# A change to a kernel

A Trainium2 kernel in raw Bass. Each change is traced through the code before it is run; then its result is given, and at the end why.

## The inputs

From the reference program:

~~~python
kernel_name = 'mk_adj_ffn_d1_adj_r2_368e29'
~~~

The reference program's inputs, by name, type and shape:

~~~text
x: float32 [2048, 256]
adj: int32 [2048, 2048]
L0_gnn_W_self: float32 [256, 256]
L0_gnn_b_self: float32 [256]
L0_gnn_W_nb: float32 [256, 256]
L0_gnn_b_nb: float32 [256]
L0_gnn_W_comb: float32 [512, 256]
L0_gnn_b_comb: float32 [256]
L0_ffn_gate_w: float32 [256, 8]
L0_ffn_gate_b: float32 [8]
L0_ffn_w1: float32 [8, 256, 1024]
L0_ffn_b1: float32 [8, 1024]
L0_ffn_w2: float32 [8, 1024, 256]
L0_ffn_b2: float32 [8, 256]
~~~

## The kernel

This version passes the check below. Parts that the changes do not touch are left out, as marked.

~~~python
from contextlib import ExitStack
import concourse.bass as bass
from concourse import mybir
F32 = mybir.dt.float32
F16 = mybir.dt.float16
BF16 = mybir.dt.bfloat16
I32 = mybir.dt.int32
U32 = mybir.dt.uint32
ALU = mybir.AluOpType
ACT = mybir.ActivationFunctionType
AX = mybir.AxisListType.X
RADD = bass.bass_isa.ReduceOp.add
AT = bass.IndirectOffsetOnAxis
P = 128
EPS = 1e-5
TOP_EXP = 15
def wait(eng, sem, value):
    if isinstance(value, int) and value <= 0:
        return
    eng.wait_ge(sem, value)
def gnn_moe_kernel(nc, x, adj, w_self, b_self, w_nb, b_nb, w_comb, b_comb,
                   gate_w, gate_b, w1, b1, w2, b2, out):
    N, D = x.shape
    E, _, I = w1.shape
    KD = D // P
    KI = I // P
    NT = N // P
    HJ = NT // 2
    SLOT_TILES = (2 * N + E * (P - 1)) // P
    BLOCKS = N // P
    ROW = D + 2
    assert NT == 2 * E and BLOCKS * E == P and KD == 2
    hrows = nc.dram_tensor("hrows", [N, ROW], F32, kind="Internal").ap()
    idtab = nc.dram_tensor("idtab", [P, P], I32, kind="Internal").ap()
    idtab_flat = idtab.rearrange("b (s a) -> (b s) a", a=1)
    with ExitStack() as ctx:
        def sb(name, shape, dt):
            return ctx.enter_context(nc.sbuf_tensor(name, shape, dt))
        def psum(name, shape, dt):
            return ctx.enter_context(nc.psum_tensor(name, shape, dt))
        def sem(name):
            return ctx.enter_context(nc.semaphore(name))
# ... lines 43 to 45 left out
        XH = sb("XH", [P, NT, D + 2], F16)
        XL = sb("XL", [P, NT, D], F16)
# ... lines 48 to 59 left out
        NB = E * KI + 2 * KD
# ... lines 61 to 69 left out
        ident_f = sb("ident_f", [P, P], F32)
        ident_b = sb("ident_b", [P, P], BF16)
        ident_h = sb("ident_h", [P, P], F16)
        before = sb("before", [P, P], BF16)
# ... lines 74 to 89 left out
        h32 = sb("h32", [P, D], F32)
        hT = sb("hT", [P, KD, P], F32)
        hrow = sb("hrow", [P, 2, ROW], F32)
# ... lines 93 to 110 left out
        ediff = sb("ediff", [P, 1], F32)
        eplus = sb("eplus", [P, 1], F32)
        gate0 = sb("gate0", [P, 1], F32)
# ... lines 114 to 147 left out
        tcol = sb("tcol", [P, 3], F32)
        blk_i = sb("blk_i", [P, 1], I32)
        expert_blk = sb("expert_blk", [P, E], F32)
        ids = sb("ids", [P, P], I32)
        tok_i = sb("tok_i", [P, 2, P], I32)
        tok_f = sb("tok_f", [P, 3, P], F32)
        beyond = sb("beyond", [P, P], F32)
        tile_src = sb("tile_src", [P, SLOT_TILES], I32)
        tile_dst = sb("tile_dst", [P, SLOT_TILES], I32)
        ids_now = sb("ids_now", [P, 2, 2], I32)
        src_now = sb("src_now", [P, 2], I32)
        dst_now = sb("dst_now", [P, 2], I32)
        tile_choice = sb("tile_choice", [P, SLOT_TILES], F32)
        tile_expert = sb("tile_expert", [1, SLOT_TILES], I32)
# ... lines 162 to 174 left out
        bank = [psum(f"bank{i}", [P, 512], F32) for i in range(8)]
# ... lines 176 to 212 left out
        s_hst = [sem(f"s_hst{u}") for u in range(2)]
        s_idst = [sem(f"s_idst{u}") for u in range(2)]
# ... lines 215 to 228 left out
        s_h = sem("s_h")
# ... lines 230 to 234 left out
        s_gate = sem("s_gate")
        s_shift = sem("s_shift")
        s_pexp = sem("s_pexp")
        s_vdiff = sem("s_vdiff")
        s_ediff = sem("s_ediff")
        s_meta = sem("s_meta")
        s_chosen = sem("s_chosen")
        s_rank = sem("s_rank")
        s_dest = sem("s_dest")
        s_hlo = sem("s_hlo")
        s_hhi = sem("s_hhi")
        s_sq = sem("s_sq")
        s_fro = sem("s_fro")
        s_scl = sem("s_scl")
        s_frc = sem("s_frc")
        s_scale = sem("s_scale")
        s_whi = sem("s_whi")
        s_wlo = sem("s_wlo")
        s_cnt = sem("s_cnt")
        s_tab = sem("s_tab")
        s_blk = sem("s_blk")
        s_ids = sem("s_ids")
        s_tokf = sem("s_tokf")
        s_tabT = sem("s_tabT")
        s_table = sem("s_table")
        s_prm = sem("s_prm")
        s_param = sem("s_param")
        s_b2 = sem("s_b2")
        s_xg = [sem(f"s_xg{u}") for u in range(2)]
        s_src = sem("s_src")
        s_idn = sem("s_idn")
        s_dst = sem("s_dst")
        s_xgT = sem("s_xgT")
        s_xgc = sem("s_xgc")
        s_wsel = sem("s_wsel")
# ... lines 270 to 285 left out
        def stage_w(u):
            return w_stage[:, u].rearrange("p (k i) -> p k i", k=KD if u == 0 else KI)
        def wsplit(u, e):
            if u == 0:
                hi, lo = W1H[:, e], W1L[:, e]
            else:
                hi, lo = W2S[:, e, :, 0:D], W2S[:, e, :, D:2 * D]
            return hi.rearrange("p a k i -> p (a k) i"), lo.rearrange("p a k i -> p (a k) i")
        ROUTE_LAST = NT + 1
        SLOT_LAST = NT + 2
        LAST = NT + 3
        def graph_steps(eng, step):
            for s in range(6):
                step(s, s % 2, s // 2)
            with eng.Fori(0, NT // 2 - 5) as q:
                for u in range(2):
                    step(q * 2 + (6 + u), u, q + 3)
            for s in range(NT - 4, LAST + 1):
                step(s, s % 2, s // 2)
        def is_step(s, lo, hi):
            return not isinstance(s, int) or lo <= s <= hi
        def slot_steps(eng, step, new_round=None, rounds=(SLOT_TILES - 3) // 4, end=SLOT_TILES):
            step(0, 0, 0)
            step(1, 1, 0)
            with eng.Fori(0, rounds) as q:
                if new_round:
                    new_round()
                for j in range(4):
                    step(q * 4 + (2 + j), j % 2, q * 2 + (1 + j // 2), j == 3)
            if new_round:
                new_round()
            for t in range(2 + 4 * rounds, end):
                step(t, t % 2, t // 2)
# ... lines 319 to 321 left out
        def _(sp):
# ... lines 323 to 333 left out
            def load_w(i, u, k):
                src = w1_t if u == 0 else w2_t
                e = k
                sp.dma_start(stage_w(u), src[bass.ds(e, 1)].rearrange("a p k i -> p (a k) i")).then_inc(s_w[u], 16)
            load_w(0, 0, 0)
            load_w(1, 1, 0)
            def step(s, u, k):
                if isinstance(s, int) and s == NT - 1:
                    sp.wait_ge(s_tr[1], NT)
                    sp.dma_start(b2_all, b2.rearrange("e d -> (e d)").partition_broadcast(P).rearrange("p (e d) -> p e d", e=E)).then_inc(s_b2, 16)
                if is_step(s, 0, NT - 1):
                    wait(sp, s_h, s - 1)
                    wait(sp, s_x1st[u], 16 * k)
                    sp.dma_start(x1[:, u], x_t[bass.ds(s, 1)].rearrange("t p d -> p (t d)")).then_inc(s_x[u], 16)
                if is_step(s, 1, NT - 2):
                    wait(sp, s_wlo, s)
                    load_w(s + 1, 1 - u, k + u)
                if is_step(s, 1, NT):
                    wait(sp, s_x1, s)
                    sp.dma_start(out_t[bass.ds(s - 1, 1)].rearrange("t p d -> p (t d)"), x1[:, 1 - u]).then_inc(s_x1st[1 - u], 16)
                if is_step(s, 2, ROUTE_LAST):
                    wait(sp, s_hlo, s - 1)
                    wait(sp, s_meta, s - 1)
                    sp.dma_start(hrows_t[bass.ds(s - 2, 1)].rearrange("t p d -> p (t d)"), hrow[:, u]).then_inc(s_hst[u], 16)
            graph_steps(sp, step)
            sp.wait_ge(s_whi, NT)
            sp.wait_ge(s_agg, NT)
            sp.wait_ge(s_table, 2)
            def step(t, u, k, last_of_round=False):
                e = sp.value_load(tile_expert[0:1, bass.ds(t, 1)], min_val=0, max_val=E - 1)
                wait(sp, s_mm1[1], t - 1)
                sp.dma_start(w1h_now[:, u], W1H[:, bass.ds(e, 1)].rearrange("p a k i -> p (a k) i")).then_inc(s_wnow[u], 16)
            slot_steps(sp, step)
        @block.gpsimd
        def _(pool):
            for t in (ident_f, ident_b, ident_h):
                pool.memset(t[:], 0.0).then_inc(s_gps, 1)
            pool.memset(before[:], 1.0).then_inc(s_gps, 1)
            pool.memset(zero_ids[:], 0).then_inc(s_gps, 1)
            pool.wait_ge(s_gps, 5)
            pool.dma_start(idtab, zero_ids[:]).then_inc(s_idz, 16)
            def load_adj(s, u):
                pool.dma_start(adj_rows[:, u], adj_t[bass.ds(s, 1)].rearrange("t p j -> p (t j)")).then_inc(s_adj[u], 16)
            load_adj(0, 0)
            load_adj(1, 1)
            for t in (ident_f, ident_b, ident_h):
                pool.affine_select(out=t[:], in_=t[:], compare_op=ALU.not_equal, fill=1.0, base=0,
                                   pattern=[[-1, P]], channel_multiplier=1).then_inc(s_const, 1)
# ... lines 382 to 386 left out
            pool.memset(minus_half[:], -0.5).then_inc(s_const, 1)
            pool.iota(iota_e[:], pattern=[[1, E]], base=0, channel_multiplier=0, allow_small_or_imprecise_dtypes=True).then_inc(s_const, 1)
            pool.iota(expert_base[:], pattern=[[N, E]], base=0, channel_multiplier=0, allow_small_or_imprecise_dtypes=True).then_inc(s_const, 1)
            pool.iota(expert_blk[:], pattern=[[BLOCKS, E]], base=0, channel_multiplier=0, allow_small_or_imprecise_dtypes=True).then_inc(s_const, 1)
            pool.iota(iota_p[:], pattern=[[0, 1]], base=0, channel_multiplier=1, allow_small_or_imprecise_dtypes=True).then_inc(s_const, 1)
            pool.iota(iota_f[:], pattern=[[1, P]], base=0, channel_multiplier=0, allow_small_or_imprecise_dtypes=True).then_inc(s_const, 1)
            pool.iota(slot_ids[:].rearrange("p (t c) -> p t c", c=2), pattern=[[2 * P, NT], [1, 2]], base=0, channel_multiplier=2).then_inc(s_const, 1)
            pool.wait_ge(s_const, 14)
            for g in range(4):
                part = slice(4 * g, 4 * g + 4)
                pool.wait_ge(s_lnv, g + 1)
                pool.tensor_tensor(ln_rs[:, part], ln_ve[:, part], minus_half[:, part], ALU.pow).then_inc(s_rstd, 1)
            pool.wait_ge(s_idz, 16)
            pool.wait_ge(s_tr[1], 1)
            load_adj(2, 0)
            pool.wait_ge(s_b1q, 2)
            pool.partition_all_reduce(b1fro[:], b1q[:], P, RADD).then_inc(s_b1f, 1)
            def step(s, u, k):
                if is_step(s, 4, LAST):
                    wait(pool, s_dest, s - 3)
                    pool.nop(nofuse=True)
                    pool.tensor_copy(ids_now[:, u], slot_ids[:, bass.ds((s - 4) * 2, 2)]).then_inc(s_idn, 1)
                    wait(pool, s_idn, s - 3)
                    pool.nop(nofuse=True)
                    for c in range(2):
                        pool.indirect_dma_start(out=idtab_flat, out_offset=AT(ap=dest_i[:, u, c:c + 1], axis=0),
                                                in_=ids_now[:, u, c:c + 1], in_offset=None).then_inc(s_idst[u], 16)
                if is_step(s, 2, ROUTE_LAST):
                    wait(pool, s_hst[u], 16 * (k - 1))
                    pool.nop(nofuse=True)
                    wait(pool, s_h, s - 1)
                    pool.nop(nofuse=True)
                    halves = hrow[:, u, 0:D].bitcast(F16)
                    pool.tensor_copy(halves[:, 0:D], h32[:]).then_inc(s_hhi, 1)
                    wait(pool, s_hhi, s - 1)
                    pool.nop(nofuse=True)
                    pool.tensor_tensor(halves[:, D:2 * D], h32[:], halves[:, 0:D], ALU.subtract).then_inc(s_hlo, 1)
                if is_step(s, 0, NT - 4):
                    wait(pool, s_tr[1], s + 2)
                    pool.nop(nofuse=True)
                    load_adj(s + 3, 1 - u)
                if is_step(s, 1, NT):
                    wait(pool, s_ve, s)
                    pool.nop(nofuse=True)
                    pool.tensor_tensor(rs2[:, 1 - u:2 - u], ve2[:, 1 - u:2 - u], minus_half[:, 0:1], ALU.pow).then_inc(s_pow, 1)
                    wait(pool, s_pow, s)
                    pool.nop(nofuse=True)
                    pool.tensor_scalar(nmr2[:, 1 - u:2 - u], rs2[:, 1 - u:2 - u], mv2[:, 1 - u, 0:1], -1.0, ALU.mult, ALU.mult).then_inc(s_rs, 1)
                if is_step(s, 0, NT - 1):
                    wait(pool, s_sq, s + 1)
                    pool.nop(nofuse=True)
                    pool.partition_all_reduce(fro_now[:, u:u + 1], ssq[:, u:u + 1], P, RADD).then_inc(s_fro, 1)
            graph_steps(pool, step)
            for u in range(2):
                pool.wait_ge(s_idst[u], 32 * (NT // 2))
            pool.wait_ge(s_blk, 1)
            pool.indirect_dma_start(out=ids[0:SLOT_TILES, :], out_offset=None, in_=idtab,
                                    in_offset=AT(ap=blk_i[0:SLOT_TILES, 0:1], axis=0)).then_inc(s_ids, 16)
            for u in range(2):
                pool.wait_ge(s_hst[u], 16 * (NT // 2))
                pool.wait_ge(s_x1st[u], 16 * (NT // 2))
            pool.wait_ge(s_table, 1)
            def gather(t, u):
                pool.tensor_copy(src_now[:, u:u + 1], tile_src[:, bass.ds(t, 1)]).then_inc(s_src, 1)
                wait(pool, s_src, t + 1)
                pool.nop(nofuse=True)
                pool.indirect_dma_start(out=xg[:, u], out_offset=None, in_=hrows,
                                        in_offset=AT(ap=src_now[:, u:u + 1], axis=0)).then_inc(s_xg[u], 16)
            def gather_next(t, u):
                wait(pool, s_wsel, t - 1)
                pool.nop(nofuse=True)
                wait(pool, s_xgT, t - 1)
                pool.nop(nofuse=True)
                gather(t, u)
            gather(0, 0)
            gather(1, 1)
            pool.wait_ge(s_table, 4)
            gather_next(2, 0)
            def scatter(t, u):
                pool.tensor_copy(dst_now[:, u:u + 1], tile_dst[:, bass.ds(t, 1)]).then_inc(s_dst, 1)
                wait(pool, s_dst, t + 1)
                pool.nop(nofuse=True)
                wait(pool, s_yg, t + 1)
                pool.nop(nofuse=True)
                wait(pool, s_add, 16 * t)
                pool.nop(nofuse=True)
                pool.indirect_dma_start(out=out, out_offset=AT(ap=dst_now[:, u:u + 1], axis=0),
                                        in_=yg[:, u], in_offset=None, bounds_check=N - 1, oob_is_err=False,
                                        compute_op=ALU.add).then_inc(s_add, 16)
            def step(t, u, k, last_of_round=False):
                if is_step(t, 0, SLOT_TILES - 4):
                    gather_next(t + 3, 1 - u)
                if is_step(t, 1, SLOT_TILES):
                    scatter(t - 1, 1 - u)
            slot_steps(pool, step, rounds=(SLOT_TILES - 7) // 4, end=SLOT_TILES + 1)
            pool.wait_ge(s_add, 16 * SLOT_TILES)
        @block.scalar
        def _(act):
            def high(g):
                act.wait_ge(s_xn, g + 1)
                act.activation(XH[:, 4 * g:4 * g + 4, 0:D], x0[:, 4 * g:4 * g + 4], ACT.Copy).then_inc(s_xh, 1)
            high(0)
            for i, (src, dst) in enumerate(((bank[2], selfT), (bank[3], nbT))):
                act.wait_ge(s_setT, i + 1)
                act.activation(dst, src[:].rearrange("p (k d) -> p k d", k=KD), ACT.Copy).then_inc(s_setTc, 1)
            for g in range(1, 4):
                high(g)
            for i, (src, dst) in enumerate(((bank[4], ws_prod), (bank[5], wn_prod))):
                act.wait_ge(s_setP, i + 1)
                act.activation(dst[:], src[:].rearrange("p (k d) -> p k d", k=KD), ACT.Copy).then_inc(s_setPc, 1)
            def step(s, u, k):
                if is_step(s, 1, NT):
                    wait(act, s_pre, s)
                    wait(act, s_rdeg, s)
                    wait(act, s_prec, s - 1)
                    act.activation(mean_nb[:], pre_ps[:, 0:D], ACT.Copy, scale=rdeg[:, 1 - u:2 - u]).then_inc(s_nb, 1)
                if is_step(s, 2, ROUTE_LAST):
                    wait(act, s_ht, s - 1)
                    wait(act, s_lg, s - 2)
                    act.activation(hT[:], hT_ps, ACT.Copy).then_inc(s_htc, 1)
                if is_step(s, 0, NT - 1):
                    wait(act, s_agg, s + 1)
                    wait(act, s_pre, s)
                    act.activation(cT[:], agg_ps[u][:].rearrange("p (k s) -> p k s", s=P), ACT.Copy).then_inc(s_ctc, 1)
                if is_step(s, 1, NT):
                    hi, _ = wsplit(1 - u, bass.ds(k if u else k - 1, 1))
                    wait(act, s_scale, s)
                    act.activation(hi, stage_w(1 - u), ACT.Copy,
                                   scale=w_scale[:, bass.ds(s - 1, 1)].bitcast(F32)).then_inc(s_whi, 1)
                if is_step(s, 2, ROUTE_LAST):
                    wait(act, s_shift, s - 1)
                    act.activation(pexp[:], lshift[:], ACT.Exp, accum_out=psum_e[:]).then_inc(s_pexp, 1)
                if is_step(s, 0, NT - 1):
                    junk, _ = wsplit(u, bass.ds(k, 1))
                    wait(act, s_w[u], 16 * (k + 1))
                    wait(act, s_frc, s - 1)
                    act.activation(junk, stage_w(u), ACT.Square, accum_out=ssq[:, u:u + 1]).then_inc(s_sq, 1)
                if is_step(s, 1, NT):
                    wait(act, s_rs, s)
                    wait(act, s_ht, s - 1)
                    wait(act, s_hlo, s - 1)
                    act.activation(h32[:], x1[:, 1 - u], ACT.Identity, bias=nmr2[:, 1 - u:2 - u], scale=rs2[:, 1 - u:2 - u]).then_inc(s_h, 1)
                if is_step(s, 2, ROUTE_LAST):
                    wait(act, s_vdiff, s - 1)
                    act.activation(ediff[:], vdiff[:], ACT.Exp).then_inc(s_ediff, 1)
            graph_steps(act, step)
            act.wait_ge(s_param, 1)
            act.wait_ge(s_wlo, NT)
            act.wait_ge(s_table, 2)
            def step(t, u, k, last_of_round=False):
                e = act.value_load(tile_expert[0:1, bass.ds(t, 1)], min_val=0, max_val=E - 1)
                for half in range(2):
                    wait(act, s_mm1[half], t + 1)
                    wait(act, s_hidl[half], t)
                    for c in range(4 * half, 4 * half + 4):
                        src = bank[1 + 2 * u + half][:, (c % 4) * P:(c % 4 + 1) * P]
                        ins = act.activation(act32[:, c], src, ACT.Relu, scale=scaleA[:, bass.ds(e, 1)],
                                             bias=biasA[:, bass.ds(e, 1), c:c + 1].rearrange("p a c -> p (a c)"))
                    ins.then_inc(s_act[half], 1)
            slot_steps(act, step)
        @block.vector
        def _(dve):
            def mask(s, u, half):
                wait(dve, s_tr[half], s + 1)
                wait(dve, s_agg, s - 1)
                dve.tensor_scalar(maskT[:, u, HJ * half:HJ * (half + 1)], mask_ps[half], 0.0, None,
                                  ALU.is_gt).then_inc(s_mask[half], 1)
            for g in range(7):
# ... lines 555 to 558 left out
                if 1 <= g < 5:
# ... lines 560 to 563 left out
                    dve.wait_ge(s_aggr, 4 * g)
                    dve.tensor_scalar(ln_ve[:, part], ln_mv[:, part, 1], EPS, None, ALU.add).then_inc(s_lnv, 1)
                if 2 <= g < 6:
                    dve.wait_ge(s_rstd, g - 1)
# ... lines 568 to 581 left out
            PIECES = 4
            PIECE = KD * I // PIECES
# ... lines 584 to 596 left out
            GATE = 11
            SLOT = 3
            LN = 2
# ... lines 600 to 602 left out
            for i in range(2 * KD):
                dve.tensor_scalar(bias_cols[:, i], ones_b[:], bT[:, E * KI + i:E * KI + i + 1], None, ALU.mult).then_inc(s_bcols, 1)
            dve.tensor_tensor(b1sq, bT[:, 0:E * KI], bT[:, 0:E * KI], ALU.mult).then_inc(s_b1s, 1)
            dve.wait_ge(s_b1s, 1)
            dve.tensor_reduce(b1q[:], b1sq.rearrange("p (e c) -> p e c", e=E), AX, ALU.add).then_inc(s_b1q, 1)
            def step(s, u, k):
                o = 1 - u
                if is_step(s, 1, NT):
                    col = bass.ds(s - 1, 1)
                    wait(dve, s_fro, s)
                    dve.tensor_scalar(half_exp[:, col], fro_now[:, o:o + 1].bitcast(I32), 24, None, ALU.logical_shift_right).then_inc(s_scl, 1)
                    dve.tensor_copy(fro[:, col], fro_now[:, o:o + 1]).then_inc(s_frc, 1)
                    wait(dve, s_scl, s)
                    dve.tensor_scalar(w_scale[:, col], half_exp[:, col], -float(2 ** 23), float((189 + TOP_EXP) * 2 ** 23),
                                      ALU.mult, ALU.add).then_inc(s_scale, 1)
                if isinstance(s, int) and s == 0:
                    mask(1, 1, 0)
                    mask(1, 1, 1)
                    dve.wait_ge(s_setP, 3)
                    dve.tensor_tensor(bias[:], bank[6][:, 0:D], bias[:], ALU.add).then_inc(s_bias, 1)
                low = (s - 1, o, k if u else k - 1) if is_step(s, 1, NT - 1) else None
                pieces = 0
                def low_pieces(n):
                    nonlocal pieces
                    for i in range(pieces, min(pieces + n, PIECES) if low else 0):
                        low_part(*low, i)
                        pieces = i + 1
# ... lines 630 to 633 left out
                if finishes:
                    wait(dve, s_nb, c + 1)
                    dve.tensor_tensor(pre[:], mean_nb[:], pre_ps[:, D:2 * D], ALU.add).then_inc(s_prec, 1)
                if finishes:
                    wait(dve, s_prec, c + 1)
                    wait(dve, s_x[o], 16 * (k + u))
                    dve.scalar_tensor_tensor(out=x1[:, o], in0=pre[:], scalar=0.0, in1=x1[:, o],
                                             op0=ALU.max, op1=ALU.add).then_inc(s_x1, 1)
                if finishes:
                    wait(dve, s_x1, c + 1)
# ... lines 644 to 649 left out
                if slots:
                    wait(dve, s_rank, s - 2)
                    dve.tensor_tensor(place[:], rank_ps, expert_base[:], ALU.add).then_inc(s_slot, 1)
                if routes:
                    dve.tensor_tensor(lg[:], lg_ps, gb[:], ALU.add).then_inc(s_lgc, 1)
                if finishes:
                    wait(dve, s_ln, f + 2)
                    dve.tensor_scalar(ve2[:, o:o + 1], mv2[:, o, 1:2], EPS, None, ALU.add).then_inc(s_ve, 1)
                if counts:
                    wait(dve, s_agg, s + 1)
                    wait(dve, s_nb, s - 1)
                    dve.tensor_scalar(deg[:, u:u + 1], deg_ps, 1.0, None, ALU.max).then_inc(s_deg, 1)
                if routes:
                    wait(dve, s_lgc, r + 1)
                    dve.tensor_reduce(lmax[:], lg[:], AX, ALU.max).then_inc(s_gate, 1)
                if counts:
                    wait(dve, s_deg, s + 1)
                    dve.reciprocal(rdeg[:, u:u + 1], deg[:, u:u + 1]).then_inc(s_rdeg, 1)
                if slots:
                    dve.tensor_tensor(chosen_sum[:], chosen_sum[:], chosen[:, o], ALU.add).then_inc(s_slot, 1)
                    wait(dve, s_slot, (s - 3) * SLOT + 2)
                    for c in range(2):
                        ins = dve.tensor_tensor_reduce(pjunk[:, c], place[:], pick[:, o, c], 1.0, 0.0, ALU.mult, ALU.add, dest[:, c:c + 1])
                    ins.then_inc(s_slot, 1)
                if routes:
                    wait(dve, s_gate, g + 1)
                    dve.tensor_scalar(lshift[:], lg[:], lmax[:], None, ALU.subtract).then_inc(s_shift, 1)
                if slots:
                    wait(dve, s_slot, (s - 3) * SLOT + 3)
                    wait(dve, s_idst[o], 32 * (k - 2 + u))
                    dve.tensor_copy(dest_i[:, o], dest[:]).then_inc(s_dest, 1)
                low_pieces(1)
                if routes:
                    wait(dve, s_pexp, r + 1)
                    dve.reciprocal(prec[:], psum_e[:]).then_inc(s_gate, 1)
                    low_pieces(1)
                    wait(dve, s_gate, g + 2)
                    dve.tensor_scalar(prob[:], pexp[:], prec[:], None, ALU.mult).then_inc(s_gate, 1)
                    low_pieces(1)
                    wait(dve, s_gate, g + 3)
                    dve.nop(nofuse=True)
                    dve.max(top[:], prob[:]).then_inc(s_gate, 1)
                    low_pieces(1)
                    wait(dve, s_gate, g + 4)
                    dve.tensor_tensor(vdiff[:], top[:, 1:2], top[:, 0:1], ALU.subtract).then_inc(s_vdiff, 1)
                    dve.max_index(top_i[:], top[:], prob[:]).then_inc(s_gate, 1)
                if is_step(s, 0, NT - 3):
                    mask(s + 2, u, 0)
                if routes:
                    wait(dve, s_gate, g + 5)
                    dve.tensor_copy(top_f[:], top_i[:, 0:2]).then_inc(s_gate, 1)
                    wait(dve, s_ediff, r + 1)
                    dve.tensor_scalar(eplus[:], ediff[:], 1.0, None, ALU.add).then_inc(s_gate, 1)
                if is_step(s, 0, NT - 3):
                    mask(s + 2, u, 1)
                if routes:
                    wait(dve, s_gate, g + 6)
                    for c in range(2):
                        dve.tensor_scalar(pick[:, u, c], iota_e[:], top_f[:, c:c + 1], None, ALU.is_equal).then_inc(s_gate, 1)
                    wait(dve, s_gate, g + 7)
                    dve.reciprocal(gate0[:], eplus[:]).then_inc(s_gate, 1)
                    wait(dve, s_gate, g + 9)
                    wait(dve, s_rank, r - 1)
                    dve.tensor_tensor(chosen[:, u], pick[:, u, 0], pick[:, u, 1], ALU.add).then_inc(s_chosen, 1)
                    wait(dve, s_gate, g + 10)
                    wait(dve, s_hst[u], 16 * (k - 1))
                    meta = hrow[:, u, D:ROW]
                    dve.tensor_copy(meta[:, 0:1], gate0[:]).then_inc(s_gate, 1)
                    dve.scalar_tensor_tensor(out=meta[:, 1:2], in0=ediff[:], scalar=-1.0, in1=gate0[:],
                                             op0=ALU.add, op1=ALU.mult).then_inc(s_meta, 1)
                low_pieces(PIECES)
            graph_steps(dve, step)
            dve.wait_ge(s_cnt, 1)
            n = 0
            def link(*group):
                nonlocal n
                for ins in group:
                    ins.then_inc(s_tab, 1)
                    n += 1
                dve.wait_ge(s_tab, n)
            link(dve.tensor_copy(cnt[:], cnt_ps))
            link(dve.tensor_scalar(cnt_i[:], cnt[:], float(P - 1), None, ALU.add))
            link(dve.tensor_scalar(tiles_i[:], cnt_i[:], 7, None, ALU.logical_shift_right))
            link(dve.tensor_copy(ntile[:], tiles_i[:]))
# ... lines 734 to 744 left out
            link(*[dve.tensor_tensor_reduce(tjunk[:, i], t[:], owns[:], 1.0, 0.0, ALU.mult, ALU.add, tcol[:, i:i + 1])
                   for i, t in enumerate((blk, left, iota_e))])
            dve.tensor_copy(blk_i[:], tcol[:, 0:1]).then_inc(s_blk, 1)
            dve.wait_ge(s_b1f, 1)
            m = 0
            def plink(ins):
                nonlocal m
                ins.then_inc(s_prm, 1)
                m += 1
                dve.wait_ge(s_prm, m)
            step_bits = float(2 ** 23)
            by_tensor = "p (e u) -> p e u"
            plink(dve.tensor_scalar(w_inv[:], half_exp[:], step_bits, float((65 - TOP_EXP) * 2 ** 23), ALU.mult, ALU.add))
            plink(dve.tensor_scalar(hq[:], b1fro[:], 2.0, None, ALU.mult))
            plink(dve.scalar_tensor_tensor(out=hq[:], in0=fro[:].rearrange(by_tensor, u=2)[:, :, 0], scalar=2.0 * D, in1=hq[:],
                                           op0=ALU.mult, op1=ALU.add))
            plink(dve.tensor_scalar(h_half[:], hq[:].bitcast(I32), 24, None, ALU.logical_shift_right))
            plink(dve.tensor_scalar(h_scale[:], h_half[:], -step_bits, float((189 + TOP_EXP) * 2 ** 23), ALU.mult, ALU.add))
            plink(dve.tensor_scalar(h_inv[:], h_half[:], step_bits, float((65 - TOP_EXP) * 2 ** 23), ALU.mult, ALU.add))
            inv = w_inv[:].bitcast(F32).rearrange(by_tensor, u=2)
            plink(dve.tensor_tensor(scaleA[:], h_scale[:].bitcast(F32), inv[:, :, 0], ALU.mult))
            plink(dve.tensor_tensor(scaleY[:], h_inv[:].bitcast(F32), inv[:, :, 1], ALU.mult))
            hs = h_scale[:].bitcast(F32)
            dve.tensor_tensor(biasA[:], b1T, hs.unsqueeze(2).to_broadcast([P, E, KI]), ALU.mult).then_inc(s_param, 1)
            R = SLOT_TILES
            link(dve.tensor_scalar(beyond[0:R, :], iota_f[0:R, :], tcol[0:R, 1:2], 2.0 * N, ALU.is_ge, ALU.mult))
            dve.wait_ge(s_ids, 16)
            link(dve.tensor_scalar(tok_i[0:R, 0], ids[0:R, :], 1, None, ALU.logical_shift_right),
                 dve.tensor_scalar(tok_i[0:R, 1], ids[0:R, :], 1, None, ALU.bitwise_and))
            link(dve.tensor_copy(tok_f[0:R, 0], tok_i[0:R, 0]),
                 dve.tensor_copy(tok_f[0:R, 2], tok_i[0:R, 1]))
            dve.tensor_tensor(tok_f[0:R, 1], tok_f[0:R, 0], beyond[0:R, :], ALU.add).then_inc(s_tokf, 1)
            dve.wait_ge(s_tabT, 1)
            dve.tensor_copy(tile_src[:], bank[4][:, 0:R]).then_inc(s_table, 1)
            dve.tensor_copy(tile_expert[:], bank[4][0:1, 192:192 + R]).then_inc(s_table, 1)
            dve.tensor_copy(tile_dst[:], bank[4][:, 64:64 + R]).then_inc(s_table, 1)
            dve.tensor_copy(tile_choice[:], bank[4][:, 128:128 + R]).then_inc(s_table, 1)
            dve.wait_ge(s_table, 4)
            for i in range(PIECES):
                low_part(NT - 1, 1, E - 1, i)
            dve.wait_ge(s_b2, 16)
            def rows_turned(t, u):
                wait(dve, s_xgT, t + 1)
                wait(dve, s_mm1[1], t - 1)
                dve.tensor_copy(xgT[:, u], bank[0][:, 0:2 * P].bitcast(F16).rearrange("p (j s) -> p j s", s=P)).then_inc(s_xgc, 1)
                meta = xg[:, u, D:ROW]
                dve.scalar_tensor_tensor(out=gate[:, bass.ds(t, 1)], in0=meta[:, 1:2], scalar=tile_choice[:, bass.ds(t, 1)],
                                         in1=meta[:, 0:1], op0=ALU.mult, op1=ALU.add).then_inc(s_wsel, 1)
            def rows_out(t, u):
                e = dve.value_load(tile_expert[0:1, bass.ds(t, 1)], min_val=0, max_val=E - 1)
                wait(dve, s_mm2, t + 1)
                wait(dve, s_yg, t)
                dve.scalar_tensor_tensor(out=y32, in0=bank[5 + u][:, D:2 * D], scalar=scaleY[:, bass.ds(e, 1)],
                                         in1=b2_all[:, bass.ds(e, 1)].rearrange("p a d -> p (a d)"),
                                         op0=ALU.mult, op1=ALU.add).then_inc(s_ylo, 1)
                wait(dve, s_ylo, t + 1)
                dve.scalar_tensor_tensor(out=y32, in0=bank[5 + u][:, 0:D], scalar=scaleY[:, bass.ds(e, 1)],
                                         in1=y32, op0=ALU.mult, op1=ALU.add).then_inc(s_y32, 1)
                wait(dve, s_y32, t + 1)
                wait(dve, s_wsel, t + 1)
                if not isinstance(t, int) or t >= 2:
                    wait(dve, s_add, (t - 1) * 16)
                dve.tensor_scalar(yg[:, u], y32, gate[:, bass.ds(t, 1)], None, ALU.mult).then_inc(s_yg, 1)
            rows_turned(0, 0)
            def step(t, u, k, last_of_round=False):
                for half in range(2):
                    part = slice(4 * half, 4 * half + 4)
                    wait(dve, s_act[half], t + 1)
                    wait(dve, s_mm2, t - 1)
                    dve.tensor_copy(hid_h[:, u, part], act32[:, part]).then_inc(s_hidh[half], 1)
                    wait(dve, s_hidh[half], t + 1)
                    dve.tensor_tensor(hid_l[:, u, part], act32[:, part], hid_h[:, u, part], ALU.subtract).then_inc(s_hidl[half], 1)
                    if half == 0 and is_step(t, 0, SLOT_TILES - 2):
                        rows_turned(t + 1, 1 - u)
                if not isinstance(t, int) or t >= 1:
                    rows_out(t - 1, 1 - u)
# ... lines 821 to 823 left out
        def _(pe):
            def transpose_rows(s, u, k):
                wait(pe, s_adj[u], 16 * (k + 1))
                for half in range(2):
                    wait(pe, s_mask[half], s)
                    for j in range(HJ):
                        at = (half * HJ + j) * P
                        ins = pe.transpose(mask_ps[half][:, j], adj_rows[:, u, at:at + P], ident_b[:])
                    ins.then_inc(s_tr[half], 1)
            def aggregate(s, u, half):
                for j in range(HJ * half, HJ * (half + 1)):
                    if isinstance(s, int) and s == 0 and j % 4 == 0:
                        pe.wait_ge(s_xl, j // 4 + 1)
                    for kd in range(KD):
                        cols = slice(kd * P, (kd + 1) * P)
                        pe.matmul(agg_ps[u][:, cols], XH[:, j, cols], maskT[:, u, j], start=(j == 0 and kd == 0), stop=False)
                        pe.matmul(agg_ps[u][:, cols], XL[:, j, cols], maskT[:, u, j], start=False, stop=(j == NT - 1 and kd == KD - 1))
# ... lines 841 to 850 left out
            for i, (src, dst) in enumerate(((selfT, bank[4]), (nbT, bank[5]))):
# ... lines 852 to 857 left out
                if i == 0:
                    pe.wait_ge(s_small, 96)
                    pe.transpose(bank[7][:, 0:NB], b_rows, ident_f[0:NB, 0:NB]).then_inc(s_b1T, 1)
            def bias_product():
                pe.wait_ge(s_bcols, 2 * KD)
                for i in range(2 * KD):
                    ins = pe.matmul(bank[6][:, 0:D], bias_cols[:, i], raw_comb[:, i], start=(i == 0), stop=(i == 2 * KD - 1))
                ins.then_inc(s_setP, 1)
                pe.wait_ge(s_setPc, 2)
                pe.wait_ge(s_bias, 1)
                pe.wait_ge(s_b1q, 1)
            def step(s, u, k):
                if is_step(s, 0, NT - 1):
                    wait(pe, s_mask[0], s + 1)
                    wait(pe, s_ctc, s - 1)
                    aggregate(s, u, 0)
                if is_step(s, 0, NT - 2):
                    transpose_rows(s + 1, 1 - u, k + u)
                if is_step(s, 0, NT - 1):
                    wait(pe, s_mask[1], s + 1)
                    aggregate(s, u, 1)
                if is_step(s, 1, NT):
                    wait(pe, s_ctc, s)
                    wait(pe, s_prec, s - 1)
                    for kd in range(KD):
                        pe.matmul(pre_ps[:, 0:D], cT[:, kd], wn_prod[:, kd], start=(kd == 0), stop=(kd == KD - 1))
                    for kd in range(KD):
                        pe.matmul(pre_ps[:, D:2 * D], cT[:, KD + kd], ws_prod[:, kd], start=(kd == 0), stop=False)
                    pe.matmul(pre_ps[:, D:2 * D], ident_f[:], bias[:], start=False, stop=True).then_inc(s_pre, 1)
                if is_step(s, 2, ROUTE_LAST):
                    wait(pe, s_h, s - 1)
                    wait(pe, s_htc, s - 2)
                    for kd in range(KD):
                        ins = pe.transpose(hT_ps[:, kd], h32[:, kd * P:(kd + 1) * P], ident_f[:])
                    ins.then_inc(s_ht, 1)
                if is_step(s, 0, NT - 1):
                    for kd in range(KD):
                        cols = slice(kd * P, (kd + 1) * P)
                        dst = agg_ps[u][:, D + kd * P:D + (kd + 1) * P]
                        pe.matmul(dst, XH[:, bass.ds(s, 1), cols].rearrange("p a d -> p (a d)"), ident_h[:], start=True, stop=False)
                        ins = pe.matmul(dst, XL[:, bass.ds(s, 1), cols].rearrange("p a d -> p (a d)"), ident_h[:], start=False, stop=True)
                    if isinstance(s, int) and s == 0:
                        pe.wait_ge(s_setPc, 1)
                    wait(pe, s_rdeg, s)
                    for j in range(NT):
                        ins = pe.matmul(deg_ps, maskT[:, u, j], XH[:, j, D:D + 1], start=(j == 0), stop=(j == NT - 1))
                    ins.then_inc(s_agg, 1)
                if isinstance(s, int) and s == 0:
                    bias_product()
                if is_step(s, 3, SLOT_LAST):
                    wait(pe, s_chosen, s - 2)
                    wait(pe, s_dest, s - 3)
                    wait(pe, s_lgc, s - 2)
                    pe.matmul(rank_ps, before[:], chosen[:, 1 - u], start=True, stop=False)
                    pe.matmul(rank_ps, ones_b[:], chosen_sum[:], start=False, stop=True).then_inc(s_rank, 1)
                if is_step(s, 2, ROUTE_LAST):
                    wait(pe, s_htc, s - 1)
                    wait(pe, s_lgc, s - 2)
                    for kd in range(KD):
                        ins = pe.matmul(lg_ps, hT[:, kd], gw[:, kd], start=(kd == 0), stop=(kd == KD - 1))
                    ins.then_inc(s_lg, 1)
            graph_steps(pe, step)
            pe.wait_ge(s_dest, NT)
            pe.matmul(cnt_ps, ones_b[:], chosen_sum[:], start=True, stop=True).then_inc(s_cnt, 1)
            pe.wait_ge(s_tokf, 1)
            R = SLOT_TILES
            for i in range(3):
                pe.transpose(bank[4][:, 64 * i:64 * i + R], tok_f[0:R, i], ident_f[0:R, 0:R])
            pe.transpose(bank[4][0:1, 192:192 + R], tcol[0:R, 2:3], ident_f[0:R, 0:R]).then_inc(s_tabT, 1)
            def turn_rows(t, u, k):
                wait(pe, s_xg[u], 16 * (k + 1))
                for j in range(4):
                    ins = pe.transpose(bank[0][:, 64 * j:64 * (j + 1)].bitcast(F16), xg[:, u, j * 64:(j + 1) * 64].bitcast(F16), ident_h[:])
                ins.then_inc(s_xgT, 1)
            def expert_of(t):
                return pe.value_load(tile_expert[0:1, bass.ds(t, 1)], min_val=0, max_val=E - 1)
            def up(e, t, u, c):
                if c == 0:
                    wait(pe, s_xgc, t + 1)
                dst = bank[1 + 2 * u + c // 4][:, (c % 4) * P:(c % 4 + 1) * P]
                for kd in range(KD):
# ... lines 939 to 943 left out
                    ins = pe.matmul(dst, lo, xgT[:, u, kd], start=False, stop=(kd == KD - 1))
                if c % 4 == 3:
                    ins.then_inc(s_mm1[c // 4], 1)
            def down(e, t, u, c):
                if c % 4 == 0:
                    wait(pe, s_hidl[c // 4], t + 1)
                both = W2S[:, bass.ds(e, 1), c].rearrange("p a d -> p (a d)")
                hi = W2S[:, bass.ds(e, 1), c, 0:D].rearrange("p a d -> p (a d)")
                pe.matmul(bank[5 + u][:], hid_h[:, u, c], both, start=(c == 0), stop=False)
                ins = pe.matmul(bank[5 + u][:, 0:D], hid_l[:, u, c], hi, start=False, stop=(c == KI - 1))
                if c == KI - 1:
                    ins.then_inc(s_mm2, 1)
            pe.wait_ge(s_table, 2)
            turn_rows(0, 0, 0)
            pe.wait_ge(s_wlo, NT)
            pe.wait_ge(s_wnow[0], 16)
            e_last = e_next = None
            def new_round():
                nonlocal e_last, e_next
                e_last = e_next = None
            def step(t, u, k, last_of_round=False):
                nonlocal e_last, e_next
                e_now = expert_of(t) if e_next is None else e_next
                if e_last is None and is_step(t, 1, SLOT_TILES):
                    e_last = expert_of(t - 1)
                for c in range(KI):
                    if c == KI - 1 and is_step(t, 0, SLOT_TILES - 2):
                        wait(pe, s_wnow[1 - u], 16 * (k + u + 1))
                    up(e_now, t, u, c)
                    if is_step(t, 1, SLOT_TILES):
                        down(e_last, t - 1, 1 - u, c)
                    if c == 3 and is_step(t, 0, SLOT_TILES - 2):
                        turn_rows(t + 1, 1 - u, k + u)
                    if c == 5:
                        e_next = expert_of(t + 1) if is_step(t, 0, SLOT_TILES - 2) and not last_of_round else None
                e_last = e_now
# ... lines 980 to 982 left out
_INS = ['x', 'adj', 'L0_gnn_W_self', 'L0_gnn_b_self', 'L0_gnn_W_nb', 'L0_gnn_b_nb', 'L0_gnn_W_comb', 'L0_gnn_b_comb',
        'L0_ffn_gate_w', 'L0_ffn_gate_b', 'L0_ffn_w1', 'L0_ffn_b1', 'L0_ffn_w2', 'L0_ffn_b2']
_OUTS = [((2048, 256), 'float32')]
def kernel(**inputs):
# ... lines 987 to 992 left out
    for name in _INS:
        a = _np.ascontiguousarray(inputs[name])
        arrays[f"in_{name}_dram"] = a
        args.append(nc.dram_tensor(f"in_{name}_dram", a.shape, _mybir.dt.from_np(a.dtype), kind="ExternalInput").ap())
    for i, (shape, dtype) in enumerate(_OUTS):
        dt = _mybir.dt.from_np(_np.dtype(dtype))
        args.append(nc.dram_tensor(f"out_{i}_dram", shape, dt, kind="ExternalOutput").ap())
# ... lines 1000 to 1004 left out
~~~

## The check

Each version is built for the chip and then run in the instruction-level simulator with its race detector on. The run must end, and the outputs must be finite and agree with the reference within bounds. A version can fail by a data race, a semaphore race, a deadlock, NaN or inf, wrong values, a read of memory that it has not written, or a refusal by the build. The simulator fills memory that was never written with NaN and refuses most reads of bytes that still belong to an earlier tile.

## Change 1, to the kernel above

~~~diff
--- before.py
+++ after.py
@@ -254,6 +254,7 @@
         s_tab = sem("s_tab")
         s_blk = sem("s_blk")
         s_ids = sem("s_ids")
+        s_tok = sem("s_tok")
         s_tokf = sem("s_tokf")
         s_tabT = sem("s_tabT")
         s_table = sem("s_table")
@@ -358,7 +359,7 @@
             graph_steps(sp, step)
             sp.wait_ge(s_whi, NT)
             sp.wait_ge(s_agg, NT)
-            sp.wait_ge(s_table, 2)
+            sp.wait_ge(s_table, 1)
             def step(t, u, k, last_of_round=False):
                 e = sp.value_load(tile_expert[0:1, bass.ds(t, 1)], min_val=0, max_val=E - 1)
                 wait(sp, s_mm1[1], t - 1)
@@ -403,21 +404,24 @@
             pool.partition_all_reduce(b1fro[:], b1q[:], P, RADD).then_inc(s_b1f, 1)
             def step(s, u, k):
                 if is_step(s, 4, LAST):
-                    wait(pool, s_dest, s - 3)
+                    wait(pool, s_idst[u], 32 * (k - 2))
                     pool.nop(nofuse=True)
                     pool.tensor_copy(ids_now[:, u], slot_ids[:, bass.ds((s - 4) * 2, 2)]).then_inc(s_idn, 1)
                     wait(pool, s_idn, s - 3)
+                    pool.nop(nofuse=True)
+                    wait(pool, s_dest, s - 3)
                     pool.nop(nofuse=True)
                     for c in range(2):
                         pool.indirect_dma_start(out=idtab_flat, out_offset=AT(ap=dest_i[:, u, c:c + 1], axis=0),
                                                 in_=ids_now[:, u, c:c + 1], in_offset=None).then_inc(s_idst[u], 16)
                 if is_step(s, 2, ROUTE_LAST):
-                    wait(pool, s_hst[u], 16 * (k - 1))
-                    pool.nop(nofuse=True)
-                    wait(pool, s_h, s - 1)
-                    pool.nop(nofuse=True)
                     halves = hrow[:, u, 0:D].bitcast(F16)
-                    pool.tensor_copy(halves[:, 0:D], h32[:]).then_inc(s_hhi, 1)
+                    if is_step(s, 2, NT - 1):
+                        wait(pool, s_hst[u], 16 * (k - 1))
+                        pool.nop(nofuse=True)
+                        wait(pool, s_h, s - 1)
+                        pool.nop(nofuse=True)
+                        pool.tensor_copy(halves[:, 0:D], h32[:]).then_inc(s_hhi, 1)
                     wait(pool, s_hhi, s - 1)
                     pool.nop(nofuse=True)
                     pool.tensor_tensor(halves[:, D:2 * D], h32[:], halves[:, 0:D], ALU.subtract).then_inc(s_hlo, 1)
@@ -445,21 +449,21 @@
             for u in range(2):
                 pool.wait_ge(s_hst[u], 16 * (NT // 2))
                 pool.wait_ge(s_x1st[u], 16 * (NT // 2))
-            pool.wait_ge(s_table, 1)
-            def gather(t, u):
-                pool.tensor_copy(src_now[:, u:u + 1], tile_src[:, bass.ds(t, 1)]).then_inc(s_src, 1)
-                wait(pool, s_src, t + 1)
-                pool.nop(nofuse=True)
+            pool.wait_ge(s_table, 2)
+            def gather(u, rows):
                 pool.indirect_dma_start(out=xg[:, u], out_offset=None, in_=hrows,
-                                        in_offset=AT(ap=src_now[:, u:u + 1], axis=0)).then_inc(s_xg[u], 16)
+                                        in_offset=AT(ap=rows, axis=0)).then_inc(s_xg[u], 16)
             def gather_next(t, u):
                 wait(pool, s_wsel, t - 1)
                 pool.nop(nofuse=True)
                 wait(pool, s_xgT, t - 1)
                 pool.nop(nofuse=True)
-                gather(t, u)
-            gather(0, 0)
-            gather(1, 1)
+                pool.tensor_copy(src_now[:, u:u + 1], tile_src[:, bass.ds(t, 1)]).then_inc(s_src, 1)
+                wait(pool, s_src, t - 1)
+                pool.nop(nofuse=True)
+                gather(u, src_now[:, u:u + 1])
+            gather(0, tile_src[:, 0:1])
+            gather(1, tile_src[:, 1:2])
             pool.wait_ge(s_table, 4)
             gather_next(2, 0)
             def scatter(t, u):
@@ -504,6 +508,10 @@
                     wait(act, s_ht, s - 1)
                     wait(act, s_lg, s - 2)
                     act.activation(hT[:], hT_ps, ACT.Copy).then_inc(s_htc, 1)
+                if isinstance(s, int) and NT <= s <= ROUTE_LAST:
+                    act.wait_ge(s_hst[u], 16 * (k - 1))
+                    act.wait_ge(s_h, s - 1)
+                    act.activation(hrow[:, u, 0:D].bitcast(F16)[:, 0:D], h32[:], ACT.Copy).then_inc(s_hhi, 1)
                 if is_step(s, 0, NT - 1):
                     wait(act, s_agg, s + 1)
                     wait(act, s_pre, s)
@@ -532,7 +540,7 @@
             graph_steps(act, step)
             act.wait_ge(s_param, 1)
             act.wait_ge(s_wlo, NT)
-            act.wait_ge(s_table, 2)
+            act.wait_ge(s_table, 1)
             def step(t, u, k, last_of_round=False):
                 e = act.value_load(tile_expert[0:1, bass.ds(t, 1)], min_val=0, max_val=E - 1)
                 for half in range(2):
@@ -698,19 +706,19 @@
                 if routes:
                     wait(dve, s_gate, g + 5)
                     dve.tensor_copy(top_f[:], top_i[:, 0:2]).then_inc(s_gate, 1)
-                    wait(dve, s_ediff, r + 1)
-                    dve.tensor_scalar(eplus[:], ediff[:], 1.0, None, ALU.add).then_inc(s_gate, 1)
                 if is_step(s, 0, NT - 3):
                     mask(s + 2, u, 1)
                 if routes:
                     wait(dve, s_gate, g + 6)
                     for c in range(2):
                         dve.tensor_scalar(pick[:, u, c], iota_e[:], top_f[:, c:c + 1], None, ALU.is_equal).then_inc(s_gate, 1)
-                    wait(dve, s_gate, g + 7)
-                    dve.reciprocal(gate0[:], eplus[:]).then_inc(s_gate, 1)
-                    wait(dve, s_gate, g + 9)
+                    wait(dve, s_ediff, r + 1)
+                    dve.tensor_scalar(eplus[:], ediff[:], 1.0, None, ALU.add).then_inc(s_gate, 1)
+                    wait(dve, s_gate, g + 8)
                     wait(dve, s_rank, r - 1)
                     dve.tensor_tensor(chosen[:, u], pick[:, u, 0], pick[:, u, 1], ALU.add).then_inc(s_chosen, 1)
+                    wait(dve, s_gate, g + 9)
+                    dve.reciprocal(gate0[:], eplus[:]).then_inc(s_gate, 1)
                     wait(dve, s_gate, g + 10)
                     wait(dve, s_hst[u], 16 * (k - 1))
                     meta = hrow[:, u, D:ROW]
@@ -768,15 +776,20 @@
             dve.tensor_tensor(biasA[:], b1T, hs.unsqueeze(2).to_broadcast([P, E, KI]), ALU.mult).then_inc(s_param, 1)
             R = SLOT_TILES
             link(dve.tensor_scalar(beyond[0:R, :], iota_f[0:R, :], tcol[0:R, 1:2], 2.0 * N, ALU.is_ge, ALU.mult))
+            dve.wait_ge(s_tabT, 1)
+            dve.tensor_copy(tile_expert[:], bank[4][0:1, 192:192 + R]).then_inc(s_table, 1)
             dve.wait_ge(s_ids, 16)
-            link(dve.tensor_scalar(tok_i[0:R, 0], ids[0:R, :], 1, None, ALU.logical_shift_right),
-                 dve.tensor_scalar(tok_i[0:R, 1], ids[0:R, :], 1, None, ALU.bitwise_and))
-            link(dve.tensor_copy(tok_f[0:R, 0], tok_i[0:R, 0]),
-                 dve.tensor_copy(tok_f[0:R, 2], tok_i[0:R, 1]))
+            dve.tensor_scalar(tok_i[0:R, 0], ids[0:R, :], 1, None, ALU.logical_shift_right).then_inc(s_tok, 1)
+            dve.tensor_scalar(tok_i[0:R, 1], ids[0:R, :], 1, None, ALU.bitwise_and).then_inc(s_tok, 1)
+            dve.wait_ge(s_tok, 1)
+            dve.tensor_copy(tok_f[0:R, 0], tok_i[0:R, 0]).then_inc(s_tokf, 1)
+            dve.wait_ge(s_tok, 2)
+            dve.tensor_copy(tok_f[0:R, 2], tok_i[0:R, 1]).then_inc(s_tokf, 1)
+            dve.wait_ge(s_tokf, 1)
             dve.tensor_tensor(tok_f[0:R, 1], tok_f[0:R, 0], beyond[0:R, :], ALU.add).then_inc(s_tokf, 1)
-            dve.wait_ge(s_tabT, 1)
+            dve.wait_ge(s_tabT, 2)
             dve.tensor_copy(tile_src[:], bank[4][:, 0:R]).then_inc(s_table, 1)
-            dve.tensor_copy(tile_expert[:], bank[4][0:1, 192:192 + R]).then_inc(s_table, 1)
+            dve.wait_ge(s_tabT, 3)
             dve.tensor_copy(tile_dst[:], bank[4][:, 64:64 + R]).then_inc(s_table, 1)
             dve.tensor_copy(tile_choice[:], bank[4][:, 128:128 + R]).then_inc(s_table, 1)
             dve.wait_ge(s_table, 4)
@@ -919,11 +932,14 @@
             graph_steps(pe, step)
             pe.wait_ge(s_dest, NT)
             pe.matmul(cnt_ps, ones_b[:], chosen_sum[:], start=True, stop=True).then_inc(s_cnt, 1)
+            R = SLOT_TILES
+            pe.wait_ge(s_blk, 1)
+            pe.transpose(bank[4][0:1, 192:192 + R], tcol[0:R, 2:3], ident_f[0:R, 0:R]).then_inc(s_tabT, 1)
             pe.wait_ge(s_tokf, 1)
-            R = SLOT_TILES
-            for i in range(3):
-                pe.transpose(bank[4][:, 64 * i:64 * i + R], tok_f[0:R, i], ident_f[0:R, 0:R])
-            pe.transpose(bank[4][0:1, 192:192 + R], tcol[0:R, 2:3], ident_f[0:R, 0:R]).then_inc(s_tabT, 1)
+            pe.transpose(bank[4][:, 0:R], tok_f[0:R, 0], ident_f[0:R, 0:R]).then_inc(s_tabT, 1)
+            pe.wait_ge(s_tokf, 3)
+            pe.transpose(bank[4][:, 64:64 + R], tok_f[0:R, 1], ident_f[0:R, 0:R])
+            pe.transpose(bank[4][:, 128:128 + R], tok_f[0:R, 2], ident_f[0:R, 0:R]).then_inc(s_tabT, 1)
             def turn_rows(t, u, k):
                 wait(pe, s_xg[u], 16 * (k + 1))
                 for j in range(4):
@@ -953,7 +969,7 @@
                 ins = pe.matmul(bank[5 + u][:, 0:D], hid_l[:, u, c], hi, start=False, stop=(c == KI - 1))
                 if c == KI - 1:
                     ins.then_inc(s_mm2, 1)
-            pe.wait_ge(s_table, 2)
+            pe.wait_ge(s_table, 1)
             turn_rows(0, 0, 0)
             pe.wait_ge(s_wlo, NT)
             pe.wait_ge(s_wnow[0], 16)
~~~

### Trace

1. The hunks in order.
 - A new semaphore `s_tok` is added.
 - SP's wait before its slot loop goes from `s_table` 2 to 1.
 - Pool's `ids_now` copy waits on `s_idst[u]`; the `s_dest` wait moves below it.
 - Pool's high-half copy is limited to steps 2..NT-1.
 - Pool's first two gathers index straight from `tile_src`, `s_src` counts drop by two, and Pool waits `s_table` 2.
 - ACT takes the high-half copy for steps NT and NT+1 and waits `s_table` 1.
 - DVE's `eplus`, `pick`, `chosen` and `gate0` are reordered on `s_gate`.
 - DVE's table tail is split: `tile_expert` first, `s_tok`, three `s_tokf` counts, three `s_tabT` counts.
 - PE's four transposes into `bank[4]` are split into three groups; PE waits `s_table` 1.

2. Sizes: N = 2048, NT = 16, E = 8, SLOT_TILES = (4096 + 1016) // 128 = 39 = R. The Fori of `graph_steps` covers s = 6..11, and 12..19 are plain integers.

3. `ids_now`: could the copy overwrite ids still being read? At s = 4 the wait is 0. At s = 6, k = 3, it is 32, both scatters of s = 4. At s = 18, k = 9, it is 224 = 7 trips (4..16) × 32. Each is the full total issued so far on that slot, so partial completions cannot meet it. `wait(pool, s_dest, s - 3)` still stands before the DMA that reads `dest_i`; DVE step s-1 makes that count and writes slot o = u. This closes.

4. High half on two engines. Pool makes `s_hhi` 1..14 at s = 2..15; ACT makes 15 and 16. Can ACT's increment come before Pool's fourteenth? ACT's copy at s = 16 follows `s_h` >= 15. That `h32` write, ACT step 15, waited `s_hlo` >= 14, which is Pool's step 15 subtract, itself after `s_hhi` 14. At s = 17 the `h32` write of step 16 waited `s_hlo` 15. The counts are therefore strictly ordered.

5. The waits removed from Pool at s = 16 and 17 guarded `h32` and `hrow[:, u]`. ACT now waits `s_hst[u]` 16 × 7 = 112 (slot 0: s = 2..14; slot 1: 3..15) and `s_h`, and Pool's subtract waits `s_hhi`, so both orders pass through ACT. For a cycle: ACT step 16 needs SP's store of step 14, and ACT step 17 the store of step 15. Those need `s_meta` 13 and 14, which need ACT's `s_ediff` of steps 14 and 15, already issued. There is no cycle. The operand is an fp16 view in SBUF, legal for ACT.

6. Gate counters, GATE = 11: `lmax` 1, `prec` 2, `prob` 3, `top` 4, `top_i` 5, `top_f` 6, picks 7 and 8, `eplus` 9, `gate0` 10, meta 11. `chosen` waits g + 8, both picks; `gate0` waits g + 9, `eplus`; the meta writes wait g + 10. The `ediff` wait stands before `eplus`. The renumbering is consistent.

7. Gathers. `s_table` order is now expert 1, src 2, dst 3, choice 4, all on DVE. Pool's wait of 2 covers `tile_src`, and the column `tile_src[:, 0:1]` is int32, one index per partition. `s_src` for t = 2 is 1, t = 3 is 2, t = 38 is 37, matching t - 1. At t = 4, `src_now[:, 0]` is rewritten after `s_xgT` >= 3, so after tile 2's gather landed. Good.

8. Users of `tile_expert` at `s_table` 1. SP reads only that table, and its weight DMA keeps `s_whi` and `s_agg`. The declaration of `w1h_now` is left out, so nothing is claimed about its placement. ACT and PE still wait `s_wlo` NT, which the last `low_part` should complete after `dve.wait_ge(s_table, 4)`; its body is left out. PE's `turn_rows(0, 0, 0)` waits `s_xg[0]`, hence `s_table` 2, and writes `bank[0]` only.

9. DVE tail data. `tok_f[0:R, 0]` follows `s_tok` 1, `tok_f[0:R, 2]` follows `s_tok` 2, and the add follows `s_tokf` 1; `beyond` was linked. `s_tokf` 3 is the add. PE's first transpose waits `s_blk` 1, after `tcol` was linked, and DVE's `s_tabT` 1 wait comes after the `s_blk` increment. There is no cycle, and no read precedes its writer.

10. `bank[4]`, first group. PE writes `bank[4][0:1, 192:192 + R]` and raises `s_tabT` to 1; DVE reads it for `tile_expert`. PE's next write there waits `s_tokf` 1, made by a DVE instruction later in DVE's FIFO than that read. Write and read are ordered.

11. `bank[4]`, second group. PE writes `bank[4][:, 0:R]` and raises `s_tabT` to 2. DVE then runs `dve.wait_ge(s_tabT, 2)` and `dve.tensor_copy(tile_src[:], bank[4][:, 0:R])`. PE's next line is `pe.wait_ge(s_tokf, 3)`, then transposes into `bank[4][:, 64:64 + R]` and `[:, 128:128 + R]`. Does `s_tokf` 3 lie behind the `tile_src` read? It does not: the add that makes it stands before `dve.wait_ge(s_tabT, 2)`. Nothing PE waits on comes from the `tile_src` copy.

12. So after `s_tabT` 2 the DVE read of columns 0..38 and the PE writes to columns 64..102 and 128..166 are free to run together. Both span all 128 partitions of one 2 KiB bank, so all four quadrants. Disjoint columns do not help: the Trainium skill's PSUM page says a TensorE write and a VectorE read in one bank and quadrant at once raise a collision, whether or not they touch the same bytes. The old single `s_tabT` increment, after all four transposes, had kept DVE out until PE was finished.

13. Is the overlap likely? The add is a short operation of R × 128 elements issued before DVE waits for `s_tabT` 2, while PE works on its transpose. By the time that lands, `s_tokf` 3 is probably met, so PE's two writes are issued just as DVE starts to read. DVE's `tile_dst` and `tile_choice` reads wait `s_tabT` 3 and are safe.

14. Weighing: counters, cross-engine hand-offs and gathers close. One fault remains: an unordered PE write against a DVE read in `bank[4]`, with near-coincident timing. The values would agree if only bytes mattered, so the remaining chance of a pass lies in a check that compares bytes alone. The forecast is a PSUM bank conflict at the `tile_src` copy.

Verdict before the run: it fails with a data race (chance of passing: 32 in 100).

### Result

The version failed with a data race.

~~~text
PsumBankConflict: PSUM bank conflict (core 0): DVE READ(bank4) and the earlier PE WRITE(bank4) both use PSUM bank 4, partitions 0-31, and nothing orders them: the earlier instruction is PE instruction #1802 and engine DVE is only synchronized with PE instructions through #1800.
Prior Instruction I-5278 :  PE Matmult out=[dt.float32@bank4_set+128:[[512, 128], [1, 39]]] in=[dt.float32@ident_f_set:[[128, 39], [1, 39]], dt.float32@tok_f_set+256:[[384, 39], [1, 128]]] start_tensor_calc=True stop_tensor_calc=True is_transpose=True tile_size=(64, 128) tile_position=(0, 0)  update:S[s_tabT]++1
Current Instruction I-3272 : DVE TensorCopy wait:S[s_tabT]>=2 out=[dt.int32@tile_src_set:[[39, 128], [1, 39]]] in=[dt.float32@bank4_set:[[512, 128], [1, 39]]]  update:S[s_table]++1
~~~

## Trying a fix

Steps 11 and 12 found it: the PE write at bank4_set+128 from `tok_f` is the transpose behind `s_tokf` 3, and the DVE read at `s_tabT` 2 is the `tile_src` copy. PE needs to wait for that copy's `s_table` 2, which keeps `tile_src` early.

~~~diff
--- before.py
+++ after.py
@@ -939,4 +939,5 @@
             pe.transpose(bank[4][:, 0:R], tok_f[0:R, 0], ident_f[0:R, 0:R]).then_inc(s_tabT, 1)
             pe.wait_ge(s_tokf, 3)
+            pe.wait_ge(s_table, 2)
             pe.transpose(bank[4][:, 64:64 + R], tok_f[0:R, 1], ident_f[0:R, 0:R])
             pe.transpose(bank[4][:, 128:128 + R], tok_f[0:R, 2], ident_f[0:R, 0:R]).then_inc(s_tabT, 1)
~~~

`s_table` 2 comes from the `tile_src` copy, so both later transposes follow that read. The copy needs only `s_tabT` 2, already raised by PE, so no cycle forms. Increments 3 and 4 of `s_table` follow `s_tabT` 3, hence PE's wait. The first group stays ordered by `s_tokf` 1. The remaining risk lies in the slot phase, which the stopped run did not finish: the direct gathers, the new `s_src` counts and left-out aliases. Chance of passing: 89 in 100.

The patched version passed the check.

The pass confirms that `pe.wait_ge(s_table, 2)` orders the pair and forms no cycle; the slot phase that the forecast left open also passed, though no run tested its hunks alone, and the patched version was not run on a chip. The patch cures the fault. It gives up the overlap of the last two transposes with the `tile_src` read. Putting the first `tok_f` transpose and that read in another free bank should keep it, but the lines that would show which bank is free are left out.

## Why change 1 failed

The deciding rule is the one on the Trainium skill's PSUM page: two engines are kept apart by bank and 32-partition quadrant, not by address.

In the kernel before the change, the only `s_tabT` increment sat on the last of four transposes, and every read of this table waited for it.

A run on a chip would go wrong where the two overlap: the page reports `PSUM_COLLISION` and wrong data for colliding reads.

The trace in hindsight. The forecast was right. Step 11 decided it, by asking whether `s_tokf` 3 lies behind the `tile_src` read, and step 12 applied the bank rule.

The result settles the doubt in step 14: the check goes by bank, not by bytes alone. It names the write at columns 128..166; the write at 64..102 is equally unordered by the code.

Step 13's timing was a guess, not run, and the message does not need it: it reports missing order. Step 8 rested on the left-out body of `low_part` and left the placement of `w1h_now` open. The patched version passed with both as they were, so no second fault showed there.

To carry over. When one semaphore increment after several PE writes to a PSUM bank is split into stages, check that each later PE write to the same bank and 32-partition quadrant is ordered after the earlier stage's read, even where the columns are disjoint; otherwise give the stages separate banks or quadrants.
